# A change to a kernel

A Trainium2 kernel in raw Bass. Each change is traced through the code before it is run; then its result is given, and at the end why.

## The inputs

From the reference program:

~~~python
kernel_name = 'mk_seq_postln_d1_jaxref_r8_9aef4d'
~~~

The reference program's inputs, by name, type and shape:

~~~text
L0_attn_x: float32 [2, 2048, 128]
L0_attn_Wq: float32 [128, 512]
L0_attn_Wk: float32 [128, 512]
L0_attn_Wv: float32 [128, 128]
L0_attn_Wb: float32 [128, 4]
L0_attn_Wg: float32 [128, 128]
L0_attn_Wo: float32 [128, 128]
L0_attn_norm_w: float32 [32]
L0_ffn_gate_w: float32 [8, 128]
L0_ffn_w1: float32 [8, 128, 448]
L0_ffn_w2: float32 [8, 448, 128]
L0_ffn_w3: float32 [8, 128, 448]
~~~

## The kernel

This version passes the check below. Parts that the changes do not touch are left out, as marked.

~~~python
from contextlib import ExitStack
import numpy as np
import concourse.bass as bass
from concourse import mybir
F32 = mybir.dt.float32
F32R = mybir.dt.float32r
BF16 = mybir.dt.bfloat16
I32 = mybir.dt.int32
U32 = mybir.dt.uint32
ALU = mybir.AluOpType
ACT = mybir.ActivationFunctionType
AX = mybir.AxisListType
P = 128
B, S, D = 2, 2048, 128
H, DK, DV = 4, 128, 32
E, F, TOPK = 8, 448, 2
CAP = int(S * TOPK / E * 1.25)
FC, FT = F // P, F % P
HID = 2 * FC + 1
NT = B * S // P
NP = NT // B
U = B * H
ROWS = B * E * CAP
SPARE = 4 * P
CT = CAP // P
HALF = CAP // 2
# ... lines 27 to 33 stand in the diff
XW = D + E
XS_ZEROS = ROWS // P // 8
# ... lines 36 to 45 stand in the diff
PLACE = {f: i for i, f in enumerate(FILLS)}
def bank(kind, n, part=0):
    return PLACE[kind, n, part] % 3
def group_of(n):
    return n if n < 2 else n // 2 + 1
def chunks_in(q):
    return (q,) if q < 2 else (2 * q - 2, 2 * q - 1)
def rows_in(q):
    return slice(64 * q, 64 * q + 64) if q < 2 else slice(0, P)
def at_group(what, n):
    if 0 <= n < NP and n == chunks_in(group_of(n))[-1]:
        what(group_of(n))
def at(what, n, *rest):
    if 0 <= n < NP:
        what(n, *rest)
def wait(eng, sem, value):
    if isinstance(value, int) and value <= 0:
        return
    eng.wait_ge(sem, value)
# ... lines 65 to 98 left out
def flipped(k):
    return (XB, slice(0, YT * P), slice(0, YT * P)) if k == 0 else (REST, slice(256, 512), slice(YT * P, CAP))
def build(nc, x, xT, WkT, WqT, Wvb, Wg, Wo, norm_w, gateT, w13_in, w2, out):
    xs_d = nc.dram_tensor("slots_in", (ROWS + SPARE, W), F32, kind="Internal").ap()
    x1_d = nc.dram_tensor("x1_store", (NT * P + 2 * CAP, D), F32, kind="Internal").ap()
# ... lines 104 to 109 left out
    with ctx:
        def sb(name, shape, dt=F32):
            return ctx.enter_context(nc.sbuf_tensor(name, shape, dt))
        def sem(name):
            return ctx.enter_context(nc.semaphore(name))
        ps = ctx.enter_context(nc.psum_tensor("ps", [P, 8, 512], F32))
# ... lines 116 to 134 left out
        ids = sb("ids", [P, NP, B, TOPK])
# ... lines 136 to 149 left out
        xk = sb("xk", [P, B, NP, D])
        y = sb("y", [P, YR, B, H, P])
        gq = sb("gq", [P, 2, B, H, P])
        PT = sb("PT", [P, 2, U, P])
        V = sb("V", [P, VR, B, H * DV])
# ... lines 155 to 178 left out
        x64 = sb("x64", [P, H, 64])
        z128 = sb("z128", [P, H, 64])
        TT = sb("TT", [P, U, P])
# ... lines 182 to 203 left out
        es = sb("es", [P, 2])
        idxf = sb("idxf", [P, 2, TOPK])
        oh = sb("oh", [P, 2, TOPK, E])
        M = sb("M", [P, 2, B, E], BF16)
        pr = sb("pr", [P, 2, TOPK, E])
        cnt = sb("cnt", [P, 4])
        sc = sb("sc", [P, 4])
        sl = sb("sl", [P, 4])
        sv = sb("sv", [P, 4])
        rs = sb("rs", [P, 2])
        wv = sb("wv", [P, 2, TOPK])
        slot = sb("slot", [P, 2, 4], U32)
        w13 = sb("w13", [P, 2, 2, F])
        w13h = sb("w13h", [P, 2, 2, F], F32R)
# ... lines 218 to 225 stand in the diff
                    for k in (0, 1))
        wgs = [w_[:, 2 * H * D:2 * H * D + H * DV] for w_ in wide]
        xhs, xls = (x_[:].rearrange("p a c -> p (a c)").rearrange("p (r b t) -> p r b t", r=XR, b=B)
                    for x_ in (xeTh, xeTl))
        hb = sb("hb", [P, 2, FC + 1, CAP])
        A = hb[:].rearrange("p a c t -> p (a c t)")[:, 0:AR * U * P].rearrange("p (r u t) -> p r u t", r=AR, u=U)
        filled_s = sb("filled_s", [P, CT])
        row_m = sb("row_m", [P, CT])
        row_k = sb("row_k", [P, CT])
        row_f = sb("row_f", [P, CT])
        row = sb("row", [P, 2, CT], U32)
        gs = sb("gs", [P, 2, CT])
        ye = xk[:, 1, 0:2 * CT].rearrange("p (a i) d -> p a i d", a=2)
        rows_l = xTs[:].rearrange("p b (t d) -> p (b t) d", d=D)
# ... lines 240 to 267 left out
        emptied = {"y": (y_free, 2), "v": (v_out, 1), "kk": (a_out, 2), "gq": (gq_out, 2), "g": (g_out, 1),
                   "kq": (pt_out, 2)}
# ... lines 270 to 288 left out
        x32_out = sem("x32_out")
# ... lines 290 to 293 left out
        t64_out = sem("t64_out")
# ... lines 295 to 297 left out
        z128_out = sem("z128_out")
        w128_mm = sem("w128_mm")
        t128_out = sem("t128_out")
# ... lines 301 to 303 left out
        r_out = sem("r_out")
# ... lines 305 to 308 left out
        z_mm = sem("z_mm")
        zs_out = sem("zs_out")
# ... lines 311 to 326 left out
        acc_read = sem("acc_read")
# ... lines 328 to 360 left out
        G1 = NP // LG
# ... lines 362 to 372 left out
        def _(sp):
# ... lines 374 to 386 left out
            def load_xk(k):
                some = slice(k * NP // XK_CHUNKS, (k + 1) * NP // XK_CHUNKS)
# ... lines 389 to 408 left out
            def send_blocks(n):
# ... lines 410 to 415 left out
                for k in range(4):
                    sp.dma_start(ad_d[k::4, 0:1024].rearrange("u (r c) -> r u c", c=32),
                                 A[32 * k:32 * k + 32, n % AR, :, 32 * k:32 * k + 32]).then_inc(a_st, 16)
# ... lines 419 to 433 left out
                wait(sp, y_mm, 4 * (e - 1))
                sp.dma_start(w2s[:, we, 0:FC], w2[bass.ds(e, 1), 0:FC * P].rearrange("o (c p) d -> p (o c) d", p=P)
                             ).then_inc(w2_ld[we], 16)
                sp.dma_start(w2s[FT:P, we, FC], w2[bass.ds(e, 1), FC * P:F].rearrange("o p d -> p (o d)")
                             ).then_inc(w2_ld[we], 16)
            def store_x1(p):
                sp.wait_ge(x1_ready, p + 1)
                sp.dma_start(tile_of(x1_d[0:NT * P], p), x1[:, p % 2, :, 0, 0:D]).then_inc(x1_st[p % 2], 16)
            for p in range(NP + LAST):
                if p == 3:
                    send_inverse(0)
                at(load_blocks, p - 1)
                if p == 4:
                    send_inverse(1)
# ... lines 448 to 454 stand in the diff
                    load_xk((4, 7, 11, 15).index(p))
                at(send_blocks, p)
                if p == NP + 1:
                    load_weights(0, 0)
                    load_weights(1, 1)
            xs_n = xs_d[0:ROWS, :].rearrange("(n p i) d -> n p i d", p=P, i=CT)
            def load_slots(n, par):
                wait(sp, xeT_mm, n - 1)
                wait(sp, row_ready, n - 1)
                sp.dma_start(xe[:, par], xs_n[bass.ds(n, 1)].rearrange("o p i d -> p (o i) d")).then_inc(xe_ld[par], 16)
            sp.wait_ge(scat[0], 64 * (NP // 2))
            sp.wait_ge(scat[1], 64 * (NP // 2 - 1))
            for n in range(4):
# ... lines 468 to 504 left out
        def _(pe):
            mm = nc.tensor.matmul
# ... lines 507 to 513 left out
            def have_x(n):
                pe.wait_ge(xT_ld[n * XT_CHUNKS // NP], 16)
            def setup_keys():
                pe.wait_ge(wk_ld, 16)
                for h in range(H):
                    last = mm(ps[:, LV, D * h:D * h + D], wkT[:, h, :], wkT[:, h, :], start=True, stop=True)
                last.then_inc(setup_mm, 1)
            def setup_rest():
                pe.wait_ge(w_ld, 16 * (4 + H))
                for h in range(H):
                    last = mm(ps[:, ZA, D * h:D * h + D], wqT[:, h, :], wkT[:, h, :], start=True, stop=True)
                last.then_inc(setup_mm, 1)
                pe.wait_ge(consts_dve, 1)
                mm(ps[:, MB, 0:E], avg[:], gt[:], start=True, stop=True).then_inc(setup_mm, 1)
# ... lines 528 to 531 left out
                mm(ps[:, OB, 256:256 + E], woT[:], rx[:, D:XW], start=True, stop=True).then_inc(setup_mm, 1)
            def products(to, whole, parts, n):
                if n < XF:
                    return mm(to, whole, xTs[:, :, cols(n)], start=True, stop=True)
                hi, lo = parts
                r = n % XR
                mm(to, hi, xhs[:, r], start=True, stop=False)
                mm(to, hi, xls[:, r], start=False, stop=False)
                return mm(to, lo, xhs[:, r], start=False, stop=True)
            def keys(n, g):
                have_x(n)
                if n >= XF:
                    pe.wait_ge(xl_made, n - XF + 1)
# ... lines 545 to 550 left out
            def values(n):
                to = free_bank("v", n)
                for b in range(B):
                    last = mm(ps[:, to, VW * b:VW * b + VW], xTs[:, b, cols(n)], wvb[:], start=True, stop=True)
                last.then_inc(fill_mm, 1)
            def key_key(n, b):
                pe.wait_ge(y_free, 2 * n + 2)
                to = free_bank("kk", n, b)
                mm(ps[:, to, :], xTs[:, b, cols(n)], y[:, n % YR, b].rearrange("p h t -> p (h t)"),
                   start=True, stop=True).then_inc(fill_mm, 1)
            def queries(n, g):
                if n == 0:
                    pe.wait_ge(setup_act, 2)
                to = free_bank("gq", n, g)
                for k in range(2):
                    last = products(ps[:, to, 256 * k:256 * k + 256].rearrange("p (b t) -> p b t", b=B),
                                    Nq[:, 2 * g + k, :], [w_[:, 2 * g + k, :] for w_ in Nqs], n)
                last.then_inc(fill_mm, 1)
            def key_query(n, b):
                pe.wait_ge(gq_out, 2 * n + 2)
                to = free_bank("kq", n, b)
                mm(ps[:, to, :], xTs[:, b, cols(n)], gq[:, n % 2, b].rearrange("p h t -> p (h t)"),
                   start=True, stop=True).then_inc(fill_mm, 1)
            def gate_in(n):
                to = free_bank("g", n)
# ... lines 576 to 582 stand in the diff
                        s = slice(32 * k, 32 * k + 32)
                        last = mm(ps[s, LV, 16 * u:16 * u + 16], A[s, n % AR, u, s], xh[s, n % 2, u, :],
                                  start=True, stop=True)
                last.then_inc(z32_mm, 1)
            def w_32(n):
                pe.wait_ge(z32_out, n + 1)
                apart(pe)
                for u in range(U):
                    for k in range(4):
                        s = slice(32 * k, 32 * k + 32)
                        last = mm(ps[s, LV, 256 + 16 * u:256 + 16 * u + 16], xi[s, n % 2, u, :], z32[s, u, :],
                                  start=True, stop=True)
                last.then_inc(w32_mm, 1)
            def z_64(n):
                pe.wait_ge(x32_out, n + 1)
                apart(pe)
                for u in range(U):
                    for m in range(2):
                        s, t = slice(64 * m, 64 * m + 32), slice(64 * m + 32, 64 * m + 64)
                        last = mm(ps[s, LV, 32 * u:32 * u + 32], A[t, n % AR, u, s], x32T[t, n % 2, u, :],
                                  start=True, stop=True)
                last.then_inc(z64_mm, 1)
            def w_64(n):
                pe.wait_ge(z64_out, n + 1)
                apart(pe)
                for u in range(U):
                    for m in range(2):
                        s = slice(64 * m, 64 * m + 32)
                        last = mm(ps[s, LV, 256 + 32 * u:256 + 32 * u + 32], x32[s, u, :], z64[s, u, :],
                                  start=True, stop=True)
                last.then_inc(w64_mm, 1)
# ... lines 614 to 624 stand in the diff
                pe.wait_ge(z128_out, n + 1)
                pe.wait_ge(x64_act, n + 1)
                pe.wait_ge(x64_dve, n + 1)
                apart(pe)
# ... lines 629 to 635 stand in the diff
                if p:
                    pe.wait_ge(zs_out, p)
                    pe.wait_ge(d_out, p)
                else:
                    pe.wait_ge(consts_dve, 1)
                apart(pe)
                for b in range(B):
                    for h in range(H):
                        last = mm(ps[DV * h:DV * h + DV, CB, P * b:P * b + P], Zs[:, b, DV * h:DV * h + DV],
                                  y[:, p % YR, b, h, :], start=True, stop=True)
                last.then_inc(ks_mm, 1)
            def turn_keys(p):
                pe.wait_ge(ks_out, p + 1)
                for b in range(B):
                    last = nc.tensor.transpose(ps[:, CB, 256 + P * b:256 + P * b + P], KSt[:, b, :], ident[:])
                last.then_inc(tr1_mm, 1)
            def deltas(p):
                pe.wait_ge(r_out, p + 1)
                pe.wait_ge(t128_out, p + 1)
                apart(pe)
                for u in range(U):
                    b, h = u // H, u % H
                    last = mm(ps[DV * h:DV * h + DV, CB, P * b:P * b + P], R[:, u, :], TT[:, u, :],
                              start=True, stop=True)
                last.then_inc(dT_mm, 1)
            def turn_deltas(p):
                pe.wait_ge(dT_out, p + 1)
                for b in range(B):
                    last = nc.tensor.transpose(ps[:, CB, 256 + P * b:256 + P * b + P], dT[:, b, :], ident[:])
                last.then_inc(tr2_mm, 1)
            def state_queries(p):
                wait(pe, orms_out, p)
                apart(pe)
                for b in range(B):
                    for h in range(H):
                        mm(ps[DV * h:DV * h + DV, OB, P * b:P * b + P], Zs[:, b, DV * h:DV * h + DV],
                           gq[:, p % 2, b, h, :], start=(b == 0), stop=False, skip_group_check=True)
            def new_state(p):
# ... lines 674 to 680 stand in the diff
                    last = mm(ps[:, ZA, P * b:P * b + P], xk[:, b, p, :],
                              dl[:, H * b:H * b + H, :].rearrange("p h d -> p (h d)"),
                              start=(p == 0 and b == 0), stop=True, skip_group_check=True)
                last.then_inc(z_mm, 1)
            def outputs(p):
                pe.wait_ge(d_out, p + 1)
                pe.wait_ge(pt_out, 2 * p + 2)
                apart(pe)
                for u in range(U):
                    b, h = u // H, u % H
                    last = mm(ps[DV * h:DV * h + DV, OB, P * b:P * b + P], dl[:, u, :], PT[:, p % 2, u, :],
                              start=False, stop=True, skip_group_check=True)
                last.then_inc(o_mm, 1)
            def head_sums(p):
                pe.wait_ge(o_out, p + 1)
                mm(ps[:, OB, 256:512], heads[:], osq[:], start=True, stop=True).then_inc(sum_mm, 1)
            def project_x(p):
                if p:
                    pe.wait_ge(x1_ready, p)
                else:
                    pe.wait_ge(setup_dve, 4)
                for b in range(B):
                    mm(ps[:, MB, XW * b:XW * b + XW], xTs[:, b, cols(p)], rx[:], start=(b == 0), stop=False,
                       skip_group_check=True)
            def project(p):
                pe.wait_ge(og_out, p + 1)
                for b in range(B):
                    last = mm(ps[:, MB, XW * b:XW * b + XW], og[:, P * b:P * b + P], wox[:], start=False, stop=True,
                              skip_group_check=True)
                last.then_inc(proj_mm, 1)
            def count(p):
                if p:
# ... lines 713 to 719 stand in the diff
                for _ in range(n):
                    mm(ps[:, CB, 0:P], ident[:], ident[:], start=True, stop=True)
            setup_keys()
            pe.wait_ge(wv_ld, 16)
# ... lines 724 to 763 stand in the diff
                return nc.tensor.transpose(ps[:, at, to:to + P], xe[:, par, i, 0:D], ident[:])
            def flip_first():
                for k, tiles in enumerate((range(YT), range(YT, CT))):
                    pe.wait_ge(xe_first[k], 16)
                    for i in tiles:
                        last = turn_tile(0, i)
                    last.then_inc(xeT_mm if k else xeT_first, 1)
            def flip(n, par):
                pe.wait_ge(xe_ld[par], 8 * n + 8 * par)
                pe.wait_ge(xl_ready, 2 * n)
                wait(pe, ye_ready, CT * (n - 1))
                for i in range(CT):
                    last = turn_tile(par, i)
                last.then_inc(xeT_mm, 1)
            def hidden(n, e, we, par, first=False):
# ... lines 779 to 783 left out
                for s in range(8):
# ... lines 785 to 788 left out
                    for k, c in enumerate((c1, c3)):
# ... lines 790 to 798 left out
                        for t, (w_, x_) in enumerate(((wh, xeTh), (wh, xeTl), (wl, xeTh))):
                            last = mm(ps[:, HB[fill % 5], 0:HALF], w_[:, P * c:P * c + P], x_[:, par, cols],
                                      start=(t == 0), stop=(t == 2))
                    last.then_inc(h_mm, 1)
            def down(n, e, we, par, ahead=True):
# ... lines 804 to 806 left out
                for i in range(CT):
# ... lines 808 to 811 left out
                    for c in range(FC + 1):
                        last = mm(result_at(i), hb[:, par, c, P * i:P * i + P], w2s[:, we, c, :],
# ... lines 814 to 816 left out
            pe.wait_ge(slot_ready, NP)
# ... lines 818 to 835 left out
        def _(act):
            link = Link(act, link_act)
            af = nc.scalar.activation
# ... lines 839 to 842 left out
            def keys_out(n, g):
                src = filled("y", n, g)
                wait(act, ks_mm, n - YR + 1)
                af(y[:, n % YR, :, 2 * g:2 * g + 2, :].rearrange("p b h t -> p h b t"),
                   ps[:, src, :].rearrange("p (h b t) -> p h b t", h=2, b=B), ACT.Copy).then_inc(y_free, 1)
            def values_out(n):
# ... lines 849 to 851 left out
                af(eb[:, n % 2], both[:, :, H * DV:VW], ACT.Exp, scale=-1.0).then_inc(den_out, 1)
                wait(act, vk_out, n - VR + 1)
                af(V[:, n % VR], both[:, :, 0:H * DV], ACT.Copy).then_inc(v_out, 1)
            def key_key_out(n, b):
                src = filled("kk", n, b)
                wait(act, z128_mm, n - AR + 1)
                af(A[:, n % AR, H * b:H * b + H, :], ps[:, src, :].rearrange("p (h t) -> p h t", h=H),
                   ACT.Copy).then_inc(a_out, 1)
            def queries_out(n, g):
                src = filled("gq", n, g)
                wait(act, o_mm, n - 1)
                af(gq[:, n % 2, :, 2 * g:2 * g + 2, :].rearrange("p b h t -> p h b t"),
                   ps[:, src, :].rearrange("p (h b t) -> p h b t", h=2, b=B), ACT.Copy).then_inc(gq_out, 1)
            def gate_out(n):
                src = filled("g", n)
                wait(act, silu_out, n)
                af(G[:], ps[:, src, 0:2 * P], ACT.Copy)
                af(eg[:], ps[:, src, 0:2 * P], ACT.Exp, scale=-1.0).then_inc(g_out, 1)
            def gate_sigmoid(n):
                act.wait_ge(g_out, n + 1)
                link(af(lsg[:], eg[:], ACT.Ln, bias=one[:]))
                af(sg[:], lsg[:], ACT.Exp, scale=-1.0).then_inc(sg_out, 1)
            def key_norms(n):
                act.wait_ge(ss_ld, 16 * n + 16)
                wait(act, vk_out, n - 1)
                link(af(lns[:], ssd[:, n % 3], ACT.Ln, bias=tiny[:]))
                af(sq[:, n % 2], lns[:], ACT.Exp, scale=0.5).then_inc(sq_out, 1)
            def deltas_out(p):
                act.wait_ge(dT_mm, p + 1)
                af(dT[:], ps[:, CB, 0:256].rearrange("p (b t) -> p b t", b=B), ACT.Copy).then_inc(dT_out, 1)
            def deltas_turned(p):
                act.wait_ge(tr2_mm, p + 1)
                wait(act, o_mm, p)
                af(dl[:].rearrange("p u d -> p (u d)"), ps[:, CB, 256:512], ACT.Copy).then_inc(d_out, 1)
            def t_diag(n):
                act.wait_ge(x32_out, n + 1)
                wait(act, dT_mm, n)
                for k in range(4):
                    s = slice(32 * k, 32 * k + 32)
# ... lines 891 to 896 stand in the diff
                        s = slice(32 * k, 32 * k + 32)
                        last = af(x64[64 * b + 32 * k:64 * b + 32 * k + 32, :, 32 * k:32 * k + 32],
                                  x32[s, H * b:H * b + H, :], ACT.Copy)
                last.then_inc(x64_act, 1)
# ... lines 901 to 912 stand in the diff
                act.wait_ge(o_mm, p + 1)
                wait(act, og_out, p)
                af(osq[:], ps[:, OB, 0:2 * P], ACT.Square)
                af(o[:], ps[:, OB, 0:2 * P], ACT.Copy).then_inc(o_out, 1)
            def head_norms(p):
                act.wait_ge(sum_mm, p + 1)
                link(af(oln[:], ps[:, OB, 256:512], ACT.Ln, scale=1.0 / DV, bias=eps[:]))
                af(orms[:], oln[:], ACT.Exp, scale=-0.5).then_inc(orms_out, 1)
            def x1_rstd(p):
                act.wait_ge(ve_out, p + 1)
                link(af(vl[:], ve[:], ACT.Ln))
                af(rstd[:], vl[:], ACT.Exp, scale=-0.5).then_inc(rstd_out, 1)
            def softmax(p):
                act.wait_ge(nm_out, p + 1)
                for j in range(2):
                    last = af(e8[:, j, :], v8[:, j, :], ACT.Exp, scale=rstd[:, j:j + 1], bias=nm[:, j:j + 1],
                              accum_out=es[:, j:j + 1])
                last.then_inc(e8_out, 1)
            def w_high(e, we, k):
                act.wait_ge(ew_ld[we], 8 * e + 16 - 8 * we)
# ... lines 933 to 939 stand in the diff
                if k == XS_ZEROS:
                    act.dma_start(xs_d[ROWS:ROWS + SPARE, :].rearrange("(p r) d -> p (r d)", p=P),
                                  zeros[:, 0:SPARE // P * W]).then_inc(xs_zero, 16)
            def x_high(n):
                act.wait_ge(xT_ld[n * XT_CHUNKS // NP], 16)
                if n >= XF + XR:
                    act.wait_ge(fill_mm, PLACE["gq", n - XR, 1] + 1)
                af(xhs[:, n % XR], xTs[:, :, cols(n)], ACT.Copy).then_inc(xh_made, 1)
            def weights_high():
                af(Mks[0], Mk[:], ACT.Copy)
                af(wgs[0], wg[:], ACT.Copy)
                af(Nqs[0], Nq[:], ACT.Copy).then_inc(split_act, 1)
# ... lines 952 to 997 stand in the diff
                    at, cols, to = flipped(k)
                    af(xeTh[:, 0, to], ps[:, at, cols], ACT.Copy).then_inc(xeT_ready, 1)
            def turn(n, par):
                act.wait_ge(xeT_mm, n + 1)
                wait(act, h_mm, 8 * (n - 1))
                for k in (1, 0):
                    at, cols, to = flipped(k)
                    af(xeTh[:, par, to], ps[:, at, cols], ACT.Copy).then_inc(xeT_ready, 1)
            def gate(n, s):
                act.wait_ge(h_mm, 8 * n + s + 1)
                wait(act, h_ready, 8 * n + s - 3)
                src, to = (slice(0, P), slice(0, P)) if s % 4 else (slice(0, FT), slice(FT, P))
                af(hs[to, s % 4, :], ps[src, HB[fill_of(s) % 5], 0:HALF], ACT.Silu).then_inc(hs_ready, 1)
            def y_out(n, par):
                wait(act, y_back[par], CT * (8 * n - 8 * par))
                act.wait_ge(row_ready, n + 1)
                for i in range(CT):
                    if i in (0, YT):
                        act.wait_ge(y_mm, 2 * n + 1 + i // YT)
                    af(ye[:, par, i, :], result_at(i), ACT.Identity,
# ... lines 1018 to 1038 left out
            def normal(g):
                act.wait_ge(scale_ready, place_of(g, BY_ACT))
                for t in range(SCALED[g]):
                    rows = rows_l[:, LG * g + t, :]
                    last = af(rows, rows, ACT.Identity, scale=rstd_l[:, g, t:t + 1], bias=off_l[:, g, t:t + 1])
                last.then_inc(last_ready, 1)
            def root(g):
                act.wait_ge(var_ready, g + 1)
                link(af(ln_l[:, g], ve_l[:, g], ACT.Ln))
                af(rstd_l[:, g], ln_l[:, g], ACT.Exp, scale=-0.5).then_inc(rstd_ready, 1)
# ... lines 1049 to 1056 left out
        def _(dve):
            link = Link(dve, link_dve)
            v = nc.vector
            for t in (TT, xi, Zs, x64):
# ... lines 1061 to 1072 left out
            for k in range(4):
                link(v.tensor_scalar(spare[:, k:k + 1], pcol[:], float(ROWS + P * k), None, ALU.add))
                link(v.tensor_scalar(shift[:, k:k + 1], spare[:, k:k + 1], -1.0, float(k // TOPK * CAP - 1),
# ... lines 1076 to 1090 left out
            def inverse_in(n):
# ... lines 1092 to 1097 left out
            def z32_copy(n):
                dve.wait_ge(z32_mm, n + 1)
                wait(dve, w32_mm, n)
                v.tensor_scalar(z32[:], ps[:, LV, 0:128].rearrange("p (u c) -> p u c", u=U), low[:], None,
                                ALU.mult).then_inc(z32_out, 1)
            def x32_copy(n):
                dve.wait_ge(w32_mm, n + 1)
                dve.wait_ge(xh_out, n + 1)
                link(v.tensor_tensor(x32T[:, n % 2, :, 16:32], xh[:, n % 2],
                                     ps[:, LV, 256:384].rearrange("p (u c) -> p u c", u=U), ALU.subtract))
                wait(dve, w64_mm, n)
                wait(dve, x64_act, n)
                v.transpose(x32[:].rearrange("p u c -> p (u c)"),
                            x32T[:, n % 2].rearrange("p u c -> p (u c)")).then_inc(x32_out, 1)
            def z64_copy(n):
                dve.wait_ge(z64_mm, n + 1)
                for m in range(2):
                    s = slice(64 * m, 64 * m + 32)
                    last = v.tensor_copy(z64[s], ps[s, LV, 0:256].rearrange("p (u c) -> p u c", u=U))
                last.then_inc(z64_out, 1)
            def t64_copy(n):
                dve.wait_ge(w64_mm, n + 1)
                wait(dve, dT_mm, n)
                for m in (1, 0):
                    s = slice(64 * m, 64 * m + 32)
                    last = v.tensor_scalar(TT[s, :, 64 * m + 32:64 * m + 64],
                                           ps[s, LV, 256:512].rearrange("p (u c) -> p u c", u=U), -1.0, None, ALU.mult)
                last.then_inc(t64_out, 1)
            def x64_turned(n):
                dve.wait_ge(t64_out, n + 1)
                wait(dve, w128_mm, n)
                for u in range(U):
                    b, h = u // H, u % H
                    last = v.transpose(x64[64 * b + 32:64 * b + 64, h, 0:32], TT[0:32, u, 32:64])
                last.then_inc(x64_dve, 1)
            def keys_read(p):
                dve.wait_ge(ks_mm, p + 1)
                v.tensor_copy(KSt[:], ps[:, CB, 0:256].rearrange("p (b t) -> p b t", b=B)).then_inc(ks_out, 1)
            def residues(p):
# ... lines 1137 to 1139 left out
                v.tensor_tensor(R[:], Vk[:, p % 2], ps[:, CB, 256:512].rearrange("p (u d) -> p u d", u=U),
                                ALU.subtract).then_inc(r_out, 1)
            def state_copy(p):
                dve.wait_ge(z_mm, p + 1)
                v.tensor_copy(Zs[:], ps[:, ZA, 0:256].rearrange("p (b c) -> p b c", b=B)).then_inc(zs_out, 1)
            def scale_blocks(q):
# ... lines 1146 to 1158 left out
            def solve_first():
                dve.wait_ge(c2_out, 1)
                r = rows_in(0)
                for j in range(15):
                    m = 15 - j
                    pr_ = prod[r, 0:m * (j + 1)].rearrange("p (i c) -> p i c", c=j + 1)
                    link(v.tensor_tensor(pr_, bc(a16[r, j + 1:, j], 2, j + 1), bc(xs[r, 0, j, 0:j + 1], 1, m), ALU.mult))
                    link(v.tensor_tensor(xs[r, 0, j + 1:, 0:j + 1], xs[r, 0, j + 1:, 0:j + 1], pr_, ALU.subtract))
                v.tensor_copy(xs[r, 1], xs[r, 0].rearrange("p r c -> p c r")).then_inc(solved_first, 1)
            def masked(n, b):
                dve.wait_ge(fill_mm, PLACE["kq", n, b] + 1)
                wait(dve, o_mm, n - 1)
                v.tensor_tensor(PT[:, n % 2, H * b:H * b + H, :],
                                ps[:, bank("kq", n, b), :].rearrange("p (h t) -> p h t", h=H),
                                bc(upper[:], 1, H), ALU.mult).then_inc(pt_out, 1)
            def gated_values(p):
# ... lines 1175 to 1177 left out
            def gated_out(p):
# ... lines 1179 to 1183 left out
            def normalise(p):
# ... lines 1185 to 1198 left out
            def experts(p):
# ... lines 1200 to 1208 left out
            def offsets(p):
# ... lines 1210 to 1212 left out
            def x1_out(p, which=range(2)):
# ... lines 1214 to 1223 left out
            def place(p):
                dve.wait_ge(cum_mm, p + 1)
                acc = ps[:, ZA, 256:256 + B * E].rearrange("p (j e) -> p j e", j=B)
                v.tensor_tensor(pr[:], oh[:], bc(acc, 2, TOPK), ALU.mult).then_inc(acc_read, 1)
                dve.wait_ge(acc_read, p + 1)
                link(v.tensor_reduce(cnt[:], pr[:].rearrange("p j k e -> p (j k) e"), AX.X, ALU.add))
                link(v.tensor_tensor(sc[:], cnt[:], shift[:], ALU.add))
                link(v.scalar_tensor_tensor(out=sl[:], in0=idxf[:].rearrange("p j k -> p (j k)"), scalar=float(B * CAP),
                                            in1=sc[:], op0=ALU.mult, op1=ALU.add))
                link(v.scalar_tensor_tensor(out=sv[:], in0=cnt[:], scalar=float(CAP), in1=sl[:], op0=ALU.is_le,
# ... lines 1234 to 1238 left out
                v.scalar_tensor_tensor(out=x1[:, p % 2, :, :, D + 1], in0=cnt[:].rearrange("p (j k) -> p j k", j=B),
                                       scalar=float(CAP), in1=wv[:], op0=ALU.is_le,
                                       op1=ALU.mult).then_inc(slot_ready, 1)
            def w_low(e, we, k):
                dve.wait_ge(wh_ready, 2 * e + k + 1)
                wait(dve, h_mm, 16 * (e - 1))
                v.tensor_tensor(w13l[:, we, k, :], w13[:, we, k, :], w13h[:, we, k, :].bitcast(F32),
                                ALU.subtract).then_inc(wl_ready, 1)
            def x_rest(n):
                dve.wait_ge(xh_made, n - XF + 1)
                if n >= XF + XR:
                    dve.wait_ge(fill_mm, PLACE["gq", n - XR, 1] + 1)
                v.tensor_tensor(xls[:, n % XR], xTs[:, :, cols(n)], xhs[:, n % XR].bitcast(F32),
                                ALU.subtract).then_inc(xl_made, 1)
            def weights_low():
                dve.wait_ge(split_act, 1)
                for parts, whole in ((Mks, Mk[:]), (wgs, wg[:]), (Nqs, Nq[:])):
                    last = v.tensor_tensor(parts[1], whole, parts[0].bitcast(F32), ALU.subtract)
# ... lines 1257 to 1296 stand in the diff
                    wait(dve, y_mm, 2 * (n - 1))
                c, c3, g = chunks_of(s)
                rows_ = slice(0, P) if c3 else slice(FT, P)
                at = HB[(fill_of(s) + (1 if c3 else 0)) % 5]
                v.tensor_tensor(hb[rows_, par, c, HALF * g:HALF * g + HALF], ps[rows_, at, 0:HALF], hs[rows_, s % 4, :],
                                ALU.mult).then_inc(h_ready, 1)
            def rows(n, par, first=False):
                if first:
                    for k in range(2):
                        dve.wait_ge(xe_first[k], 16)
                else:
                    dve.wait_ge(xe_ld[par], 8 * n + 8 * par)
                v.tensor_scalar(filled_s[:], xe[:, par, :, D], 0.0, None, ALU.is_gt)
                link(v.scalar_tensor_tensor(out=row_m[:], in0=xe[:, par, :, D], scalar=-1.0, in1=spare_y[:, par],
# ... lines 1311 to 1316 left out
            def x_low(n, par, parts=(1, 0)):
                for i, k in enumerate(parts):
                    dve.wait_ge(xeT_ready, 2 * n + 1 + i)
                    at, turned, cols = flipped(k)
                    v.tensor_tensor(xeTl[:, par, cols], ps[:, at, turned], xeTh[:, par, cols].bitcast(F32),
                                    ALU.subtract).then_inc(xl_ready, 1)
            def unit(e, we, par, ahead=True, clear=False, first=False):
                n = 2 * e + par
                rows(n, par, first)
                for s in range(8):
                    gated(n, par, s)
                    if clear and s == 1:
                        v.memset(hb[0:FT, par, FC, :], 0.0)
                    if ahead and s == 5:
                        w_low(e + 1, 1 - we, par)
# ... lines 1332 to 1334 left out
            for e in range(2):
                for par in range(2):
                    unit(e, e, par, clear=e == 0, first=(e, par) == (0, 0))
# ... lines 1338 to 1378 left out
        def _(pool):
# ... lines 1380 to 1395 left out
            g.iota(ids[:], pattern=[[P, NP], [S, B], [0, TOPK]], base=1, channel_multiplier=1,
# ... lines 1397 to 1411 left out
            def scatter(p):
                last = p == NP - 1
# ... lines 1414 to 1427 left out
            def silu_of(n):
                pool.wait_ge(sg_out, n + 1)
                wait(pool, og_out, n - 1)
                g.tensor_tensor(silu[:, n % 2], G[:], sg[:], ALU.mult).then_inc(silu_out, 1)
            def scaled_values(n):
                pool.wait_ge(sq_out, n + 1)
                pool.wait_ge(v_out, n + 1)
                wait(pool, r_out, n - 1)
                g.tensor_tensor(Vk[:, n % 2], V[:, n % VR].rearrange("p j (h d) -> p (j h) d", h=H),
                                bc(sq[:, n % 2], 2, DV), ALU.mult).then_inc(vk_out, 1)
            for p in range(NP + LAST):
                if p == 1:
                    scaled_values(0)
                    pool.wait_ge(vk_out, 1)
                if p:
# ... lines 1443 to 1452 stand in the diff
                pool.wait_ge(row_ready, n + 1)
                wait(pool, y_back[par], CT * (8 * n - 8 * par))
                for i in range(CT):
                    pool.wait_ge(ye_ready, CT * n + i + 1)
                    apart(pool)
                    g.indirect_dma_start(out=x1_d[:, :], in_=ye[:, par, i, :], in_offset=None,
                                         out_offset=bass.IndirectOffsetOnAxis(ap=row[:, par, i:i + 1], axis=0),
                                         compute_op=ALU.add).then_inc(y_back[par], 16)
            for par in range(2):
                send_back(par, par)
            with pool.Fori(1, E) as i:
                for par in range(2):
                    send_back(2 * i + par, par)
            for n in BY_POOL:
# ... lines 1467 to 1496 left out
~~~

## The check

Each version is built for the chip and then run in the instruction-level simulator with its race detector on. The run must end, and the outputs must be finite and agree with the reference within bounds. A version can fail by a data race, a semaphore race, a deadlock, NaN or inf, wrong values, a read of memory that it has not written, or a refusal by the build. The simulator fills memory that was never written with NaN and refuses most reads of bytes that still belong to an earlier tile. The race detector takes semaphore waits and drains, with what follows from them, as order. Queue order serves between TensorE's matmuls and transposes, except in the row-tile case below; on another engine it does not order a compute instruction's write after an earlier compute instruction's read, whatever the distance. It also counts as data races, when nothing orders them, two engines on one PSUM bank and 32-partition quadrant, reads included; two matmuls from different row tiles of one tiling mode into one bank and quadrant; and two Pool instructions in which different Q7 cores both read or both write the same 16 partitions, the cores being counted from each operand's start partition. A wait on an engine's compute instruction covers its earlier compute instructions. Most reads of SBUF or PSUM bytes last written under another tensor's name are refused, padding included.

## Change 1, to the kernel above

~~~diff
--- before.py
+++ after.py
@@ -27,7 +27,7 @@
 W = D + 2
 EPS = 1e-5
 LG = 4
-XF, XR = 5, 5
+XF, XR = 5, 6
 SCALE = DK ** -0.5
 BLK = 16 * 32 + 16
 VW = H * DV + H
@@ -36,10 +36,10 @@
 XT_CHUNKS = 4
 XK_CHUNKS = 4
 LV, ZA, CB, OB, MB = 3, 4, 5, 6, 7
-STEP_FILLS = (("v", 1, 0), ("kk", 1, 0), ("kq", 5, 1), ("g", 4, 0), ("gq", 4, 0), ("gq", 4, 1), ("kk", 1, 1),
-              ("y", 0, 0), ("kq", 4, 0), ("y", 0, 1))
-LAST = 9
-YR, AR, VR = 4, 4, 4
+STEP_FILLS = (("v", 1, 0), ("kk", 1, 0), ("kk", 1, 1), ("kq", 6, 1), ("g", 5, 0), ("gq", 5, 0), ("gq", 5, 1),
+              ("y", 0, 0), ("y", 0, 1), ("kq", 5, 0))
+LAST = 10
+YR, AR, VR = 5, 5, 4
 def order_of_fills():
     return [(kind, p - back, part) for p in range(NP + LAST) for kind, back, part in STEP_FILLS if 0 <= p - back < NP]
 FILLS = order_of_fills()
@@ -218,8 +218,8 @@
         w13l = sb("w13l", [P, 2, 2, F], F32R)
         w2s = sb("w2s", [P, 2, FC + 1, D])
         xe = sb("xe", [P, 2, CT, W])
-        xeTh = sb("xeTh", [P, 2, CAP], F32R)
-        xeTl = sb("xeTl", [P, 2, CAP], F32R)
+        xeTh = sb("xeTh", [P, 2, XR * P], F32R)
+        xeTl = sb("xeTl", [P, 2, XR * P], F32R)
         hs = sb("hs", [P, 4, HALF])
         wide = [w_[:].rearrange("p a k f -> p (a k f)") for w_ in (w13h, w13l)]
         Mks, Nqs = ([w_[:, H * D * k:H * D * k + H * D].rearrange("p (h d) -> p h d", h=H) for w_ in wide]
@@ -448,7 +448,7 @@
                 if p > 4:
                     at_group(send_inverse, p - 2)
                 at(load_inverse, p - 3)
-                at(store_x1, p - 6)
+                at(store_x1, p - 7)
                 if p in (3, 5, 8):
                     load_xT(1 + (3, 5, 8).index(p))
                 if p in (4, 7, 11, 15):
@@ -576,7 +576,7 @@
                 products(ps[:, to, 0:2 * P].rearrange("p (b t) -> p b t", b=B), wg[:], wgs, n).then_inc(fill_mm, 1)
             def z_32(n):
                 pe.wait_ge(xh_out, n + 1)
-                wait(pe, t128_out, n)
+                wait(pe, t64_out, n)
                 apart(pe)
                 for u in range(U):
                     for k in range(4):
@@ -614,11 +614,12 @@
             def z_128(n):
                 pe.wait_ge(tdiag_out, n + 1)
                 pe.wait_ge(t64_out, n + 1)
+                pe.wait_ge(r_out, n + 1)
                 apart(pe)
                 for h in range(H):
                     for b in range(B):
                         u, s = H * b + h, slice(64 * b, 64 * b + 64)
-                        last = mm(ps[s, LV, 64 * h:64 * h + 64], A[64:128, n % AR, u, 0:64], TT[64:128, u, 64:128],
+                        last = mm(ps[s, CB, 64 * h:64 * h + 64], A[64:128, n % AR, u, 0:64], TT[64:128, u, 64:128],
                                   start=True, stop=True)
                 last.then_inc(z128_mm, 1)
             def w_128(n):
@@ -629,7 +630,7 @@
                 for h in range(H):
                     for b in range(B):
                         s = slice(64 * b, 64 * b + 64)
-                        last = mm(ps[s, LV, 256 + 64 * h:256 + 64 * h + 64], x64[s, h, :], z128[s, h, :],
+                        last = mm(ps[s, CB, 256 + 64 * h:256 + 64 * h + 64], x64[s, h, :], z128[s, h, :],
                                   start=True, stop=True)
                 last.then_inc(w128_mm, 1)
             def state_keys(p):
@@ -674,7 +675,7 @@
                 pe.wait_ge(xk_ld[p * XK_CHUNKS // NP], 16 * B)
                 pe.wait_ge(d_out, p + 1)
                 if p:
-                    pe.wait_ge(acc_read, p)
+                    wait(pe, acc_read, p - 1)
                 else:
                     pe.wait_ge(setup_act, 2)
                 for b in range(B):
@@ -713,7 +714,7 @@
                     mm(ps[:, ZA, 256:256 + B * E], rest[:], M[:, 1 - p % 2].rearrange("p b e -> p (b e)"),
                        start=False, stop=True, skip_group_check=True)
                 pe.wait_ge(M_out, p + 1)
-                pe.wait_ge(zs_out, p + 1)
+                pe.wait_ge(zs_out, min(p + 2, NP))
                 mm(ps[:, ZA, 256:256 + B * E], tri[:], M[:, p % 2].rearrange("p b e -> p (b e)"),
                    start=False, stop=True, skip_group_check=True).then_inc(cum_mm, 1)
             def keep_on(n):
@@ -724,40 +725,40 @@
             pe.wait_ge(setup_act, 1)
             for p in range(NP + LAST):
                 at(values, p - 1)
-                at(turn_keys, p - 5)
+                if p == 5:
+                    keep_on(22)
+                at(z_128, p - 6)
+                at(z_32, p - 5)
                 at(key_key, p - 1, 0)
-                at(z_128, p - 5)
-                at(project, p - 6)
-                if p == NP + 5:
-                    keep_on(9)
-                at(key_query, p - 5, 1)
-                at(w_128, p - 5)
-                at(gate_in, p - 4)
-                at(queries, p - 4, 0)
-                at(deltas, p - 5)
-                at(state_queries, p - 5)
-                at(queries, p - 4, 1)
-                at(turn_deltas, p - 5)
                 at(key_key, p - 1, 1)
                 if p == 1:
                     setup_rest()
-                at(count, p - 6)
-                if p == NP + 5:
+                at(w_128, p - 6)
+                at(w_32, p - 5)
+                at(project_x, p - 7)
+                at(project, p - 7)
+                if p == NP + 6:
+                    keep_on(9)
+                at(key_query, p - 6, 1)
+                at(gate_in, p - 5)
+                at(queries, p - 5, 0)
+                at(deltas, p - 6)
+                at(state_queries, p - 6)
+                at(z_64, p - 5)
+                at(turn_deltas, p - 6)
+                at(queries, p - 5, 1)
+                at(new_state, p - 6)
+                at(outputs, p - 6)
+                at(state_keys, p - 5)
+                at(w_64, p - 5)
+                at(keys, p, 0)
+                at(turn_keys, p - 5)
+                at(count, p - 7)
+                if p == NP + 6:
                     keep_on(36)
-                if p == 4:
-                    keep_on(22)
-                at(z_32, p - 4)
-                at(outputs, p - 5)
-                at(project_x, p - 5)
-                at(keys, p, 0)
-                at(w_32, p - 4)
-                at(new_state, p - 5)
-                at(key_query, p - 4, 0)
-                at(z_64, p - 4)
-                at(state_keys, p - 4)
-                at(head_sums, p - 5)
                 at(keys, p, 1)
-                at(w_64, p - 4)
+                at(head_sums, p - 6)
+                at(key_query, p - 5, 0)
             def turn_tile(par, i):
                 at, cols, _ = flipped(i // YT)
                 to = cols.start + P * (i % YT)
@@ -891,6 +892,7 @@
                     last = af(TT[s, :, 32 * k:32 * k + 32], x32T[s, n % 2], ACT.Copy)
                 last.then_inc(tdiag_out, 1)
             def x64_diag(n):
+                act.wait_ge(x32_out, n + 1)
                 wait(act, w128_mm, n)
                 for b in range(B):
                     for k in range(2):
@@ -901,12 +903,12 @@
             def z128_copy(n):
                 act.wait_ge(z128_mm, n + 1)
                 wait(act, w128_mm, n)
-                af(z128[:], ps[:, LV, 0:256].rearrange("p (h c) -> p h c", h=H), ACT.Copy).then_inc(z128_out, 1)
+                af(z128[:], ps[:, CB, 0:256].rearrange("p (h c) -> p h c", h=H), ACT.Copy).then_inc(z128_out, 1)
             def t128_copy(n):
                 act.wait_ge(w128_mm, n + 1)
                 for b in range(B):
                     last = af(TT[0:64, H * b:H * b + H, 64:128],
-                              ps[64 * b:64 * b + 64, LV, 256:512].rearrange("p (h c) -> p h c", h=H), ACT.Copy,
+                              ps[64 * b:64 * b + 64, CB, 256:512].rearrange("p (h c) -> p h c", h=H), ACT.Copy,
                               scale=-1.0)
                 last.then_inc(t128_out, 1)
             def outputs_out(p):
@@ -933,7 +935,7 @@
                 wait(act, h_mm, 16 * (e - 1))
                 af(w13h[:, we, k, :], w13[:, we, k, :], ACT.Copy).then_inc(wh_ready, 1)
             def clear(p, i):
-                k = 6 * (p - 6) + i - 2
+                k = 6 * (p - 4) + i - 2
                 if 0 <= k < XS_ZEROS:
                     act.dma_start(xs_d[k * 8 * P:(k + 1) * 8 * P, :].rearrange("(p r) d -> p (r d)", p=P),
                                   zeros[:]).then_inc(xs_zero, 16)
@@ -952,46 +954,49 @@
             act.wait_ge(setup_mm, 1)
             af(Mk[:].rearrange("p h d -> p (h d)"), ps[:, LV, :], ACT.Copy).then_inc(setup_act, 1)
             for p in range(NP + LAST):
-                at(key_key_out, p - 3, 0)
-                at(z128_copy, p - 7)
-                at(t128_copy, p - 7)
-                at(x1_rstd, p - 8)
-                at(queries_out, p - 6, 0)
-                at(deltas_out, p - 7)
-                at(gate_out, p - 6)
-                at(deltas_turned, p - 7)
-                at(key_key_out, p - 3, 1)
-                if p == 3:
+                at(values_out, p - 1)
+                at(z128_copy, p - 6)
+                if p - 8 < NP - 1:
+                    at(softmax, p - 8)
+                if p >= XF:
+                    at(x_high, p)
+                clear(p, 0)
+                at(key_key_out, p - 1, 0)
+                clear(p, 1)
+                at(key_key_out, p - 1, 1)
+                if p == 1:
                     act.wait_ge(consts_dve, 1)
                     act.wait_ge(setup_mm, 2)
                     af(Nq[:].rearrange("p h d -> p (h d)"), ps[:, ZA, :], ACT.Copy, scale=SCALE).then_inc(setup_act, 1)
                     act.wait_ge(consts_pool, 1)
-                at(softmax, p - 8)
-                at(gate_sigmoid, p - 6)
-                at(key_norms, p - 5)
-                clear(p, 0)
-                at(queries_out, p - 6, 1)
-                if p == 6:
+                at(t128_copy, p - 6)
+                at(x64_diag, p - 5)
+                clear(p, 2)
+                at(gate_out, p - 5)
+                at(queries_out, p - 5, 0)
+                at(deltas_out, p - 6)
+                at(x1_rstd, p - 7)
+                if p - 7 == NP - 1:
+                    softmax(NP - 1)
+                at(deltas_turned, p - 6)
+                if p == 4:
                     act.wait_ge(setup_act, 2)
                     weights_high()
-                clear(p, 1)
-                at(outputs_out, p - 7)
-                at(t_diag, p - 6)
-                clear(p, 2)
-                if p - 7 == NP - 1:
+                clear(p, 3)
+                at(queries_out, p - 5, 1)
+                at(gate_sigmoid, p - 5)
+                at(outputs_out, p - 6)
+                clear(p, 4)
+                if p - 6 == NP - 1:
                     w_high(0, 0, 0)
-                at(keys_out, p - 2, 0)
-                at(head_norms, p - 7)
-                if p - 7 == NP - 1:
+                at(key_norms, p - 3)
+                at(t_diag, p - 5)
+                at(keys_out, p, 0)
+                at(keys_out, p, 1)
+                clear(p, 5)
+                at(head_norms, p - 6)
+                if p - 6 == NP - 1:
                     w_high(0, 0, 1)
-                clear(p, 3)
-                at(keys_out, p - 2, 1)
-                at(x64_diag, p - 6)
-                clear(p, 4)
-                at(values_out, p - 2)
-                if p > XF:
-                    at(x_high, p - 1)
-                clear(p, 5)
             def turn_first():
                 for k in (0, 1):
                     act.wait_ge(xeT_mm if k else xeT_first, 1)
@@ -1257,40 +1262,41 @@
                 last.then_inc(split_dve, 1)
             prepare()
             for p in range(NP + LAST):
+                at(masked, p - 6, 0)
+                at(z32_copy, p - 5)
+                at(x64_turned, p - 6)
+                if p - 8 < NP - 1:
+                    at(place, p - 8)
                 at(x32_copy, p - 5)
-                at(state_copy, p - 6)
-                at(masked, p - 5, 0)
-                at(z64_copy, p - 5)
-                at(keys_read, p - 5)
-                at(gated_values, p - 6)
-                at(t64_copy, p - 5)
-                if p - 6 == NP - 1:
-                    w_low(0, 0, 0)
-                at(gated_out, p - 6)
-                if p - 6 == NP - 1:
-                    w_low(0, 0, 1)
-                at(x64_turned, p - 5)
-                at(residues, p - 5)
+                at_group(scale_blocks, p - 2)
+                if p == 2:
+                    solve_first()
                 if p == XF:
                     weights_low()
                 if p >= XF:
                     at(x_rest, p)
-                at_group(scale_blocks, p - 2)
-                if p == 2:
-                    solve_first()
-                at(normalise, p - 6)
-                at(masked, p - 5, 1)
-                at(experts, p - 6)
-                at(inverse_in, p - 4)
-                at(offsets, p - 6)
-                if p - 6 == NP - 1:
+                at(normalise, p - 7)
+                at(masked, p - 6, 1)
+                at(experts, p - 7)
+                at(z64_copy, p - 5)
+                at(state_copy, p - 6)
+                at(offsets, p - 7)
+                if p - 7 == NP - 1:
                     x1_out(NP - 1, (0,))
                     place(NP - 1)
                     x1_out(NP - 1, (1,))
                     continue
-                at(x1_out, p - 6)
-                at(z32_copy, p - 4)
-                at(place, p - 6)
+                at(x1_out, p - 7)
+                at(keys_read, p - 5)
+                at(t64_copy, p - 5)
+                at(residues, p - 5)
+                at(gated_values, p - 6)
+                if p - 6 == NP - 1:
+                    w_low(0, 0, 0)
+                at(inverse_in, p - 4)
+                at(gated_out, p - 6)
+                if p - 6 == NP - 1:
+                    w_low(0, 0, 1)
             def gated(n, par, s):
                 dve.wait_ge(hs_ready, 8 * n + s + 1)
                 if s == 0:
@@ -1443,10 +1449,10 @@
                     at_group(solve, p)
                 if p == 1:
                     pool.wait_ge(solved, 1)
-                if p > 1:
-                    at(scaled_values, p - 1)
-                at(silu_of, p - 2)
-                at(scatter, p - 4)
+                if p > 2:
+                    at(scaled_values, p - 2)
+                at(silu_of, p - 3)
+                at(scatter, p - 6)
             for k in range(2):
                 pool.wait_ge(x1_st[k], 16 * (NP // 2))
             def send_back(n, par):
~~~

### Trace

1. Hunks in order.
- XR 5→6: the `xhs`/`xls` ring. STEP_FILLS reordered, LAST 9→10, YR and AR 4→5: fill banks 0–2, `y`, `A`.
- `xeTh`/`xeTl`: [P,2,640]→[P,2,768].
- SP: `store_x1` at p-7.
- `z_32` waits t64_out instead of t128_out. `z_128`/`w_128` move from bank LV to CB, with a new r_out wait.
- `new_state`: acc_read p → p-1. `count`: zs_out p+1 → min(p+2, NP). Both use bank ZA.
- PE, ACT, DVE and Pool schedules reordered; `clear` starts at step 4; `x64_diag` gains an x32_out wait; ACT reads of z128/w128 move to CB.

2. Shapes. CAP = 2048·2/8·1.25 = 640. `xhs` splits "(r b t)" with r=6, b=2: 1536/12 = 128, the chunk width. `A` takes AR·U·P = 5·8·128 = 5120 of `hb`'s 2·4·640 = 5120 elements, an exact fit. Growth is 4 KiB for `y` and 2 KiB for the two xeT tensors. Other allocations are left out, so no total can be formed.

3. Fill order. PE in step p issues v(p-1), kk(p-1,0), kk(p-1,1), kq(p-6,1), g(p-5), gq(p-5,0), gq(p-5,1), y(p,0), y(p,1), kq(p-5,0). STEP_FILLS gives the same list. ACT empties v, kk, kk, g, gq, gq, y, y in that order; DVE empties kq(p-6,0) first and kq(p-6,1) later. The orders agree.

4. Rings. `key_key_out(n)` waits z128_mm ≥ n-4, which is z_128(n-5). At p = n+1 PE issues `z_128(p-6)` = z_128(n-5) before `key_key(p-1, 0)`, so no cycle arises. `keys_out(n)` waits ks_mm ≥ n-4, state_keys(n-5); at p = n that is `state_keys(p-5)`, ahead of `keys(p, 0)`. Closed. `values_out(n)` needs scaled_values(n-4), which Pool issues at step n-2, long before.

5. Bank CB. Does `z_128(n)` overwrite something DVE still reads? Its `pe.wait_ge(r_out, n + 1)` puts it after `residues(n)`, the last CB reader of that phase. `w_128` waits z128_out; `deltas` waits t128_out, so ACT has read columns 256:512. `state_keys(p)` waits d_out p, after `deltas_turned`. Closed for CB.

6. Bank LV. `z_32(n)` writes columns 0:128 after t64_out n, and t64_copy(n-1) was the last LV reader of the previous chunk. `w_32` waits z32_out and `w_64` waits z64_out. `z_64(n)` waits x32_out. LV no longer carries z128 or w128 data. Closed.

7. Cross-engine progress. At step p: masked(p-6,0) needs kq from PE step p-1; z_32(p-5) needs inverse_in(p-5) from DVE step p-1. x32_copy(p-5) needs w_32(p-5), which PE reaches after w_128(p-6), and ACT's z128_copy(p-6) is early in its step. `place(p-8)` needs count(p-8) from PE step p-1, which needs state_copy(p-7) from DVE step p-1. Pool's scatter(p-6) waits for place(p-6), at DVE step p+2, while the solve of chunk p+1 is first used at DVE step p+5. No cycle appears.

8. Bank ZA, middle trip. At PE step s, `new_state(s-6)` writes ZA 0:256, then comes `outputs(s-6)`, `state_keys(s-5)`, and `count(s-7)`. `state_copy(s-6)` on DVE reads ZA 0:256 after z_mm. The first matmul of `count`, for p>0, is

`mm(ps[:, ZA, 256:256 + B * E], rest[:], M[:, 1 - p % 2]...)`

and stands before both `pe.wait_ge(M_out, p + 1)` and `pe.wait_ge(zs_out, min(p + 2, NP))`. Is it ordered after the DVE read of ZA? At s=12: new_state(6), then state_keys(7), which has `pe.wait_ge(zs_out, p)` with p=7, so state_copy(6) is done before count(5). The order holds through state_keys.
Against `place`: new_state(6) waits acc_read ≥ 5, place(4). place(5) reads ZA only after cum_mm 6, from count(5), later than new_state(6) on PE. Closed in the middle.

9. Bank ZA, end. NP = 2·2048/128/2 = 16. At s=21: `new_state(15)` signals z_mm 16; `outputs(15)` waits d_out 16 and pt_out 32. `at(state_keys, 16)` does nothing since 16 < NP is false, and likewise w_64, keys and turn_keys. Next is `count(14)`, whose `rest` matmul writes ZA columns 256:272 with no wait in front. DVE's `state_copy(15)` runs at its step 21, waits z_mm 16 and reads ZA 0:256.
Does an earlier PE wait cover that read? pt_out 32 comes from masked(15,1), which DVE issues before state_copy(15) in step 21. d_out is ACT's. `project(14)` waits og_out 15, from gated_out(14) in DVE step 20. None reaches state_copy(15). The wait that would, zs_out min(16,16)=16, is after the `rest` matmul.
The PSUM page states that TensorE writing and VectorE reading one bank and quadrant collide even at disjoint columns. This pair is unordered.

10. Did the earlier order have the same gap? There `count(p-6)` stood before `new_state(p-5)` in a step, so count(14) preceded new_state(15). count(15), one step later, followed `project(15)`, whose og_out 16 came from `gated_out(15)`, issued after `state_copy(15)` in the same DVE step. The new order removes that cover.

11. A second place at s=22: `count(15)` begins with its `rest` matmul on ZA, with no new_state(16) to wait acc_read. `place(14)`, at DVE step 22, reads ZA 256:272 after cum_mm 15, from count(14). PE waits between: head_sums(15) on o_out 16 (outputs_out(15), ACT step 21), project_x(15) on x1_ready 15 (x1_out(14), DVE step 21) and project(15) on og_out 16 (gated_out(15), DVE step 21). The two on DVE come before place(14) in DVE order, and ACT's outputs_out(15) does not wait for place(14). So this write into the very columns being read is also unordered. `keep_on` holds only matmuls, no wait.

12. Weighing. Fill order, rings, CB and LV close. The tail of ZA does not: first count(14)'s `rest` matmul against state_copy(15), then count(15)'s against place(14). Neither depends on timing for a detector that goes by semaphore order. No deadlock or illegal operand appears ahead of them; the SBUF total remains unformed. The forecast is a data race on PSUM bank ZA.

Verdict before the run: it fails with a data race (chance of passing: 7 in 100).

### Result

The version failed with a data race.

~~~text
PsumBankConflict: PSUM bank conflict (core 0): DVE READ(ps) and the earlier PE WRITE(ps) both use PSUM bank 4, partitions 0-31, and nothing orders them: the earlier instruction is PE instruction #2974 and engine DVE is only synchronized with PE instructions through #2965.
Prior Instruction I-4493 :  PE Matmult out=[dt.float32@ps_set+2304:[[4096, 128], [1, 16]]] in=[dt.bfloat16@M_set+16:[[32, 128], [1, 16]], dt.bfloat16@rest_set:[[128, 128], [1, 128]]] start_tensor_calc=False stop_tensor_calc=True tile_size=(128, 128) tile_position=(0, 0) 
Current Instruction I-9507 : DVE TensorCopy wait:S[z_mm]>=16 out=[dt.float32@Zs_set:[[256, 128], [1, 256]]] in=[dt.float32@ps_set+2048:[[4096, 128], [1, 256]]]  update:S[zs_out]++1
~~~

## Trying a fix

Step 9 found it: PE #2974 (I-4493) is count(14)'s `rest` matmul in bank 4 (ZA); DVE I-9507, waiting z_mm 16, is state_copy(15), synchronized only through #2965, nine matmuls earlier. Step 11's write against place(14) needs an acc_read wait too.

~~~diff
--- before.py
+++ after.py
@@ -711,9 +711,10 @@
                 last.then_inc(proj_mm, 1)
             def count(p):
+                pe.wait_ge(zs_out, min(p + 2, NP))
                 if p:
+                    pe.wait_ge(acc_read, p)
                     mm(ps[:, ZA, 256:256 + B * E], rest[:], M[:, 1 - p % 2].rearrange("p b e -> p (b e)"),
                        start=False, stop=True, skip_group_check=True)
                 pe.wait_ge(M_out, p + 1)
-                pe.wait_ge(zs_out, min(p + 2, NP))
                 mm(ps[:, ZA, 256:256 + B * E], tri[:], M[:, p % 2].rearrange("p b e -> p (b e)"),
                    start=False, stop=True, skip_group_check=True).then_inc(cum_mm, 1)
~~~

Both count matmuls now follow the latest state_copy, and count(15) also follows place(14). In middle steps state_keys(p + 2) and new_state(p + 1) already wait for these counts. At the tail, state_copy(15) needs only new_state(15), and place(14) needs only count(14) and earlier work, so no cycle appears. The main risk is another race in steps 22 to 25 or the expert phase, which the stopped run may not have reached. Chance of passing: 80 in 100.

The patched version passed the check.

The pass confirms that the two waits ahead of `count`'s `rest` matmul leave no unordered pair that the check finds; it was not run on a chip. The patch cures the fault. In mid-run both waits are already met through `state_keys` and `new_state`, so the new order falls on the tail, where `rest` gives up its overlap with `state_copy(15)`. No run tested the acc_read wait alone. Both waits could instead stand in the PE loop, for the tail steps.

## Why change 1 failed

The rule is the check's own, and the Trainium skill's PSUM page supports it: TensorE writing and VectorE reading one bank and quadrant together collide even at disjoint columns, with error 1004 and wrong reads. Before the change, `count(14)` preceded `new_state(15)`, and `og_out` covered `count(15)`. A chip run could be harmed whenever the two accesses overlap (not run).

The trace in hindsight. The forecast before the run was right. Step 9 decided it, naming the very pair.

Step 7 has one false detail: "the solve of chunk p+1 is first used at DVE step p+5". From chunk 2 on, `chunks_in` pairs chunks, so for an even p that solve also serves chunk p, which `at(inverse_in, p - 4)` reads at step p+4. That is still after `place` at step p+2, so the conclusion stands.

Step 10's last sentence is false of the cover it has just named: in the new order `project(15)` still waits for `og_out` 16 before `count(15)`, so `count(15)` stays after `state_copy(15)`. What the new order removes is `count(14)` standing before `new_state(15)`, and `place(14)` standing before `gated_out(15)`.

Step 11's second pair, `count(15)` against `place(14)`, follows from the code, but no run showed it; the patched version orders it with acc_read.

Left-out lines carried the waits of `scatter` and the increments of og_out, x1_ready and M_out. The SBUF total was left open; the build reached simulation, which settles it.

To carry over. When a software-pipelined schedule is reordered, check the drain steps: a wait inside a stage that is skipped past the last chunk may be the only order between another engine's access to a PSUM bank and quadrant and the next matmul into them.
